# A change to a kernel

A Trainium2 kernel in Tile. Each change is traced through the code before it is run; then its result is given, and at the end why.

## The inputs

The reference program's inputs, by name, type and shape:

~~~text
x: float32 [32, 96, 56, 56]
L0_conv_w1: float32 [576, 96, 1, 1]
L0_conv_g1: float32 [576]
L0_conv_b1: float32 [576]
L0_conv_m1: float32 [576]
L0_conv_v1: float32 [576]
L0_conv_w2: float32 [576, 1, 3, 3]
L0_conv_g2: float32 [576]
L0_conv_b2: float32 [576]
L0_conv_m2: float32 [576]
L0_conv_v2: float32 [576]
L0_conv_se_w1: float32 [24, 576, 1, 1]
L0_conv_se_b1: float32 [24]
L0_conv_se_w2: float32 [576, 24, 1, 1]
L0_conv_se_b2: float32 [576]
L0_conv_w3: float32 [96, 576, 1, 1]
L0_conv_g3: float32 [96]
L0_conv_b3: float32 [96]
L0_conv_m3: float32 [96]
L0_conv_v3: float32 [96]
L1_conv_ln_g: float32 [2, 96]
L1_conv_ln_b: float32 [2, 96]
L1_conv_in_w: float32 [2, 96, 384]
L1_conv_conv_w: float32 [2, 192, 4]
L1_conv_conv_b: float32 [2, 192]
L1_conv_xproj_w: float32 [2, 192, 38]
L1_conv_dt_w: float32 [2, 6, 192]
L1_conv_dt_b: float32 [2, 192]
L1_conv_A_log: float32 [2, 192, 16]
L1_conv_Dp: float32 [2, 192]
L1_conv_out_w: float32 [2, 192, 96]
L1_conv_gp_w: float32 [96, 96]
L1_conv_gp_b: float32 [96]
L1_conv_fus_w: float32 [96, 192]
L1_conv_fus_b: float32 [96]
L1_conv_bn_g: float32 [96]
L1_conv_bn_b: float32 [96]
~~~

## The kernel

This version passes the check below.

~~~python
import math
from contextlib import ExitStack
import numpy as np
import concourse.bass as bass
import concourse.tile as tile
from concourse import bass_isa, mybir
from concourse._compat import with_exitstack
from concourse.masks import make_identity
F32 = mybir.dt.float32
AF = mybir.ActivationFunctionType
ALU = mybir.AluOpType
AX = mybir.AxisListType
PSUM = bass.MemoryType.PSUM
DRAM = bass.MemoryType.DRAM
EPS = 1e-5
B, C, H, W = 32, 96, 56, 56
L = H * W
HID, RED = 576, 24
NCT = 5
CTP = [128, 128, 128, 128, 64]
NL, NS, DIN, RANK, KC = 2, 16, 192, 6, 4
LC = 784
HB = LC // 2
LP = 512
NQ = L // LC
RB = HB // W
DG = 8
DB, SN = 32, 4
SG = NS // SN
NB = DIN // 64
NT = 2 * NB * SG
TK = 112
NK = LC // TK
ROUND = 12582912.0
PE_TILES = (0, 1)
FOLD = NCT - 1
SEEN = [(ct, r) for ct in PE_TILES for r in range(4)] + [(ct, 0) for ct in range(NCT) if ct not in PE_TILES]
NSEE = len(SEEN)
G1, B1, M1, V1, G2, B2, M2, V2, SEB2, TAP = 0, 1, 2, 3, 4, 5, 6, 7, 8, 9
NHP = TAP + 9
G3, B3, M3, V3, GPB, FUSB, BNG, BNB, LNG, LNB = 0, 1, 2, 3, 4, 5, 6, 7, 8, 10
NCP = 12
@with_exitstack
def conv_mamba_kernel(ctx, tc, a, out):
    nc = tc.nc
    v, s, g, pe, sp = nc.vector, nc.scalar, nc.gpsimd, nc.tensor, nc.sync
    const = ctx.enter_context(tc.tile_pool(name="const", bufs=1))
    dram = ctx.enter_context(tc.tile_pool(name="dram", bufs=1, space=DRAM))
    def halves(ap):
        return ap.rearrange("p (a l) -> p a l", a=2)
    x1d = [out[b] for b in range(B)]
    pred = [dram.tile([C, L], F32, name=f"pred{b}", tag=f"pred{b}") for b in range(B)]
    def load(name, shape):
        t = const.tile(list(shape), F32, name=name, tag=name)
        sp.dma_start(t, a[name])
        return t
    cp = load("cp", [C, NCP])
    epsc = const.tile([128, 1], F32, name="epsc", tag="epsc")
    v.memset(epsc, EPS)
    gpw = load("gpw", [C, C])
    fusw = load("fusw", [C, 2, C])
    g2 = const.tile([C, B], F32, name="g2", tag="g2")
    stats = const.tile([C, 2, B * NQ * 2], F32, name="stats", tag="stats")
    pivot = const.tile([C, 1], F32, name="pivot", tag="pivot")
    def bn_fold(pool, gam, bet, mean, var, p, n, name):
        inv = pool.tile([p, n], F32, name=f"inv{name}", tag=f"inv{name}")
        sh = pool.tile([p, n], F32, name=f"sh{name}", tag=f"sh{name}")
        s.activation(inv, var, AF.Sqrt, bias=epsc[:p])
        v.reciprocal(inv, inv)
        v.tensor_mul(inv, inv, gam)
        v.tensor_mul(sh, mean, inv)
        v.tensor_sub(sh, bet, sh)
        return inv, sh
    with ExitStack() as ph:
        wts = ph.enter_context(tc.tile_pool(name="l0w", bufs=1))
        small = ph.enter_context(tc.tile_pool(name="l0s", bufs=2))
        xin = ph.enter_context(tc.tile_pool(name="l0x", bufs=3))
        hp3 = ph.enter_context(tc.tile_pool(name="l0hp", bufs=1))
        hid = ph.enter_context(tc.tile_pool(name="l0h", bufs=13))
        xo = ph.enter_context(tc.tile_pool(name="l0o", bufs=2))
        dps = ph.enter_context(tc.tile_pool(name="l0d", bufs=4, space=PSUM))
        mm = ph.enter_context(tc.tile_pool(name="mm", bufs=2, space=PSUM))
        def banks(name):
            return mm.tile([128, 2, 512], F32, name=name, tag="mm")
        def loadw(name, shape):
            t = wts.tile(list(shape), F32, name=name, tag=name)
            sp.dma_start(t, a[name])
            return t
        def wtile(name, shape):
            return wts.tile(list(shape), F32, name=name, tag=name)
        NPER = 3 + C + RED
        per = wtile("per", [128, NCT, NPER])
        w3, sew1 = per[:, :, 3 : 3 + C], per[:, :, 3 + C :]
        hp = loadw("hp", [128, NCT, NHP])
        w1 = loadw("w1", [C, HID])
        sp.dma_start(w3, a["w3"])
        sp.dma_start(sew1, a["sew1"])
        sew2 = loadw("sew2", [RED, NCT, 128])
        seb1 = loadw("seb1", [RED, 1])
        def fake_quant(w, p, shape, name):
            mx = small.tile([p, 1], F32, name=f"mx{name}", tag=f"mx{name}", bufs=1)
            sc = small.tile([p, 1], F32, name=f"sc{name}", tag=f"sc{name}", bufs=1)
            rs = small.tile([p, 1], F32, name=f"rs{name}", tag=f"rs{name}", bufs=1)
            q = small.tile([p, *shape], F32, name=f"q{name}", tag=f"q{name}", bufs=1)
            axis = AX.X if len(shape) == 1 else AX.XY
            v.tensor_reduce(mx, w, axis, ALU.max, apply_absolute_value=True)
            g.partition_all_reduce(sc, mx, p, bass_isa.ReduceOp.max)
            v.tensor_scalar(sc, sc, 1.0 / 127.0, None, ALU.mult)
            v.reciprocal(rs, sc)
            v.tensor_scalar(q, w, rs, None, ALU.mult)
            v.tensor_scalar(q, q, ROUND, ROUND, ALU.add, ALU.subtract)
            v.tensor_scalar(q, q, sc, None, ALU.mult)
            v.tensor_sub(q, q, w)
            v.tensor_add(w, w, q)
        xs, maps, h2s, pools, se = {}, {}, {}, {}, {}
        def load_x(b):
            if b < B:
                xs[b] = xin.tile([C, L], F32, name=f"x{b}", tag="x")
                sp.dma_start(xs[b], a["x"][b])
        load_x(0)
        load_x(1)
        fake_quant(w1, C, [HID], "w1")
        fake_quant(hp[:, :, TAP : TAP + 9], 128, [NCT, 9], "w2")
        fake_quant(w3, 128, [NCT, C], "w3")
        inv1, sh1 = bn_fold(wts, hp[:, :, G1], hp[:, :, B1], hp[:, :, M1], hp[:, :, V1], 128, NCT, "1")
        inv2, sh2 = bn_fold(wts, hp[:, :, G2], hp[:, :, B2], hp[:, :, M2], hp[:, :, V2], 128, NCT, "2")
        inv3, sh3 = bn_fold(wts, cp[:, G3 : G3 + 1], cp[:, B3 : B3 + 1], cp[:, M3 : M3 + 1], cp[:, V3 : V3 + 1], C, 1, "3")
        for o, t in enumerate((inv2, sh2, hp[:, :, SEB2])):
            v.tensor_copy(per[:, :, o], t)
        turn = wtile("turn", [128, NSEE, NPER])
        for e, (ct, r) in enumerate(SEEN):
            if ct == FOLD:
                parts = [(slice(h * 64, h * 64 + 64), slice(0, 64)) for h in range(2)]
            elif r == 0:
                parts = [(slice(0, 128), slice(0, 128))]
            else:
                parts = [(slice(r * 32, 128), slice(0, 128 - r * 32)), (slice(0, r * 32), slice(128 - r * 32, 128))]
            for rows, src in parts:
                sp.dma_start(turn[rows, e], per[src, ct])
        tinv, tsh, tseb = (turn[:, :, o : o + 1] for o in range(3))
        tw3, tsew1 = turn[:, :, 3 : 3 + C], turn[:, :, 3 + C :]
        def folded(name, t):
            to = wtile(name, [128, t.shape[-1]])
            for h in range(2):
                sp.dma_start(to[h * 64 : h * 64 + 64], t[:64])
            return to
        finv = folded("finv", inv1[:, FOLD : FOLD + 1])
        fsh = folded("fsh", sh1[:, FOLD : FOLD + 1])
        ftap = folded("ftap", hp[:, FOLD, TAP : TAP + 9])
        tsew2 = wtile("tsew2", [RED, NSEE, 128])
        for e, (ct, r) in enumerate(SEEN):
            for q in range(4):
                src = q % 2 * 32 if ct == FOLD else (q - r) % 4 * 32
                v.tensor_copy(tsew2[:, e, q * 32 : q * 32 + 32], sew2[:, ct, src : src + 32])
        eye0 = wtile("eye0", [128, 128])
        make_identity(nc, eye0)
        eye32 = wtile("eye32", [128, 32])
        v.tensor_reduce(eye32, eye0.rearrange("p (g m) -> p m g", m=32), AX.X, ALU.add)
        diag = wtile("diag", [128, len(PE_TILES), 9, 32])
        for n, ct in enumerate(PE_TILES):
            for t in range(9):
                v.tensor_scalar(diag[:, n, t, :], eye32, hp[:, ct, TAP + t : TAP + t + 1], None, ALU.mult)
        NHB = 3
        hpad = []
        for i in range(NHB):
            t = hp3.tile([128, H + 2, W + 2], F32, name=f"hpad{i}", tag=f"hpad{i}")
            v.memset(t, 0.0)
            hpad.append(t)
        hfold = hp3.tile([128, H // 2 + 2, W + 2], F32, name="hfold", tag="hfold")
        v.memset(hfold, 0.0)
        def expand(b, ct, qs):
            if not 0 <= b < B:
                return
            p = CTP[ct]
            if qs[0] == 0:
                maps[b, ct] = hpad[len(maps) % NHB]
            hb = maps[b, ct]
            for q in qs:
                ps = banks(f"c1_{b}_{ct}_{q}")
                for k in range(2):
                    c0 = q * LC + k * HB
                    pe.matmul(ps[:p, k, :HB], w1[:, ct * 128 : ct * 128 + p], xs[b][:, c0 : c0 + HB], start=True, stop=True)
                r0 = 1 + q * 2 * RB
                s.activation(
                    hb[:p, r0 : r0 + 2 * RB, 1 : W + 1].rearrange("p (a r) w -> p a r w", a=2),
                    ps[:p, :, :HB].rearrange("p a (r w) -> p a r w", w=W),
                    AF.Silu, bias=sh1[:p, ct : ct + 1], scale=inv1[:p, ct : ct + 1],
                )
        def expand_fold(b):
            if not 0 <= b < B:
                return
            w = w1[:, FOLD * 128 : FOLD * 128 + 64]
            for m in range(2):
                ps = banks(f"cf_{b}_{m}")
                for k in range(2):
                    for h in range(2):
                        c0 = h * 2 * LC + m * LC + k * HB
                        pe.matmul(ps[h * 64 : h * 64 + 64, k, :HB], w, xs[b][:, c0 : c0 + HB], start=True, stop=True)
                r0 = 1 + m * 2 * RB
                s.activation(
                    hfold[:, r0 : r0 + 2 * RB, 1 : W + 1].rearrange("p (a r) w -> p a r w", a=2),
                    ps[:, :, :HB].rearrange("p a (r w) -> p a r w", w=W), AF.Silu, bias=fsh, scale=finv,
                )
            ps = banks(f"ch_{b}")
            for h in range(2):
                r, row = slice(h * 64, h * 64 + 64), H // 2 - h
                pe.matmul(ps[r, 0, :W], w, xs[b][:, row * W : row * W + W], start=True, stop=True)
            for h in range(2):
                r = slice(h * 64, h * 64 + 64)
                s.activation(hfold[r, 0 if h else H // 2 + 1, 1 : W + 1], ps[r, 0, :W], AF.Silu, bias=fsh[r], scale=finv[r])
        def h2(b, ct, half):
            t = h2s[b, ct, half] = hid.tile([128, 4, HB], F32, name=f"h2_{b}_{ct}_{half}", tag="h2")
            return t
        def pooled(b, ct, r, half):
            if b not in pools:
                pools[b] = small.tile([128, 2, NSEE], F32, name=f"pool{b}", tag="pool", bufs=3)
            return pools[b][:, half, SEEN.index((ct, r)) : SEEN.index((ct, r)) + 1]
        def taps_pe(b, ct, half):
            if not 0 <= b < B:
                return
            n, hb = PE_TILES.index(ct), maps[b, ct]
            ps = [dps.tile([128, 512], F32, name=f"dw_{b}_{ct}_{half}_{r}", tag="dw") for r in range(4)]
            for t in range(9):
                dy, dx = divmod(t, 3)
                for r in range(4):
                    r0 = half * (H // 2) + r * RB + dy
                    for gr in range(4):
                        src, to = slice(gr * 32, gr * 32 + 32), (gr + r) % 4 * 32
                        pe.matmul(
                            ps[r][to : to + 32, :HB], diag[src, n, t, :], hb[src, r0 : r0 + RB, dx : dx + W],
                            start=t == 0, stop=t == 8, skip_group_check=True,
                        )
            to = h2(b, ct, half)
            for r in range(4):
                e = SEEN.index((ct, r))
                s.activation(
                    to[:, r, :], ps[r][:, :HB], AF.Silu, bias=tsh[:, e], scale=tinv[:, e], accum_out=pooled(b, ct, r, half)
                )
        def taps_dve(b, ct, half, ts):
            if not 0 <= b < B:
                return
            p, hb = CTP[ct], maps[b, ct]
            if ts[0] == 0:
                h2(b, ct, half)
            acc = h2s[b, ct, half][:p].rearrange("p r (y w) -> p (r y) w", w=W)
            for t in ts:
                dy, dx = divmod(t, 3)
                r0 = half * (H // 2) + dy
                src = hb[:p, r0 : r0 + H // 2, dx : dx + W]
                tap = hp[:p, ct, TAP + t : TAP + t + 1]
                if t == 0:
                    v.tensor_scalar(acc, src, tap, None, ALU.mult)
                else:
                    v.scalar_tensor_tensor(acc, src, tap, acc, ALU.mult, ALU.add)
        def taps_fold(b, ts):
            if not 0 <= b < B:
                return
            if ts[0] == 0:
                h2(b, FOLD, 0)
            acc = h2s[b, FOLD, 0].rearrange("p r (y w) -> p (r y) w", w=W)
            for t in ts:
                dy, dx = divmod(t, 3)
                src, tap = hfold[:, dy : dy + H // 2, dx : dx + W], ftap[:, t : t + 1]
                if t == 0:
                    v.tensor_scalar(acc, src, tap, None, ALU.mult)
                else:
                    v.scalar_tensor_tensor(acc, src, tap, acc, ALU.mult, ALU.add)
        def silu_dve(b, ct, half):
            if not 0 <= b < B:
                return
            e = SEEN.index((ct, 0))
            t = h2s[b, ct, half]
            s.activation(t, t, AF.Silu, bias=tsh[:, e], scale=tinv[:, e], accum_out=pooled(b, ct, 0, half))
        def squeeze(b):
            if not 0 <= b < B:
                return
            d = se[b] = {}
            hsum = d["hsum"] = small.tile([128, NSEE], F32, name=f"hsum{b}", tag="hsum")
            pool = pools.pop(b)
            v.tensor_add(hsum[:, : NSEE - 1], pool[:, 0, : NSEE - 1], pool[:, 1, : NSEE - 1])
            v.tensor_copy(hsum[:, NSEE - 1 :], pool[:, 0, NSEE - 1 :])
        def excite1(b):
            if not 0 <= b < B:
                return
            d = se[b]
            p1 = banks(f"se1_{b}")
            for e in range(NSEE):
                pe.matmul(p1[:RED, 0, 0:1], tsew1[:, e, :], d["hsum"][:, e : e + 1], start=e == 0, stop=e == NSEE - 1)
            s1 = d["s1"] = small.tile([RED, 1], F32, name=f"s1_{b}", tag="s1")
            s.activation(s1, p1[:RED, 0, 0:1], AF.Silu, bias=seb1, scale=1.0 / L)
        def excite2(b):
            if not 0 <= b < B:
                return
            d = se[b]
            p2 = banks(f"se2_{b}")
            for e in range(NSEE):
                pe.matmul(p2[:, 0, e : e + 1], tsew2[:, e, :], d["s1"], start=True, stop=True)
            gate = d["gate"] = small.tile([128, NSEE], F32, name=f"gate{b}", tag="gate")
            v.tensor_add(gate, tseb.rearrange("p e o -> p (e o)"), p2[:, 0, :NSEE])
            s.activation(gate, gate, AF.Sigmoid)
        def gated_w3(b):
            if not 0 <= b < B:
                return
            w3s = se[b]["w3s"] = small.tile([128, NSEE, C], F32, name=f"w3s{b}", tag="w3s", bufs=1)
            v.tensor_mul(w3s, tw3, se[b]["gate"].unsqueeze(2).to_broadcast([128, NSEE, C]))
            se[b]["xsum"] = small.tile([C, NQ], F32, name=f"xsum{b}", tag="xsum")
        def project(b, half):
            if not 0 <= b < B:
                return
            w3s = se[b]["w3s"]
            for q in (2 * half, 2 * half + 1):
                ps = banks(f"c3_{b}_{q}")
                for k in range(2):
                    r = 2 * (q - 2 * half) + k
                    for ct in range(NCT):
                        e = SEEN.index((ct, r if ct in PE_TILES else 0))
                        p = slice(half * 64, half * 64 + 64) if ct == FOLD else slice(0, 128)
                        h = h2s[b, ct, 0 if ct == FOLD else half]
                        pe.matmul(ps[:C, k, :HB], w3s[p, e, :], h[p, r, :], start=ct == 0, stop=ct == NCT - 1)
                x1 = se[b]["x1", q] = xo.tile([C, LC], F32, name=f"x1_{b}_{q}", tag="x1")
                s.activation(halves(x1), ps[:C, :, :HB], AF.Identity, bias=sh3, scale=inv3)
                g.tensor_add(x1, x1, xs[b][:, q * LC : (q + 1) * LC])
                sp.dma_start(x1d[b][:, q * LC : (q + 1) * LC], x1)
        def sum_x(b, half):
            if not 0 <= b < B:
                return
            for q in (2 * half, 2 * half + 1):
                v.tensor_reduce(se[b]["xsum"][:, q : q + 1], se[b].pop(("x1", q)), AX.X, ALU.add)
            if half == 1:
                xm = se[b]["xm"] = small.tile([C, 1], F32, name=f"xmean{b}", tag="xmean")
                v.tensor_reduce(xm, se[b]["xsum"], AX.X, ALU.add)
        def global_branch(b):
            if not 0 <= b < B:
                return
            d = se.pop(b)
            p3 = banks(f"gp_{b}")
            pe.matmul(p3[:C, 0, 0:1], gpw, d["xm"], start=True, stop=True)
            gp = small.tile([C, 1], F32, name=f"gp{b}", tag="gp")
            s.activation(gp, p3[:C, 0, 0:1], AF.Relu, bias=cp[:, GPB : GPB + 1], scale=1.0 / L)
            pe.matmul(p3[:C, 1, 0:1], fusw[:, 1, :], gp, start=True, stop=True)
            s.activation(g2[:, b : b + 1], p3[:C, 1, 0:1], AF.Identity, bias=cp[:, FUSB : FUSB + 1])
            xs.pop(b)
        P0, P1 = PE_TILES
        D0, D1 = (ct for ct in range(NCT) if ct not in PE_TILES and ct != FOLD)
        with tc.manual_schedule():
            expand(0, D0, range(4))
            expand(0, P0, range(4))
            for b in range(B + 1):
                silu_dve(b - 1, FOLD, 0)
                taps_dve(b, D0, 0, range(3))
                taps_pe(b, P0, 0)
                squeeze(b - 1)
                taps_dve(b, D0, 0, range(3, 5))
                excite1(b - 1)
                taps_pe(b, P0, 1)
                excite2(b - 1)
                taps_dve(b, D0, 0, range(5, 9))
                expand(b, D1, range(4))
                gated_w3(b - 1)
                silu_dve(b, D0, 0)
                taps_dve(b, D0, 1, range(7))
                project(b - 1, 0)
                taps_dve(b, D0, 1, range(7, 9))
                sum_x(b - 1, 0)
                taps_dve(b, D1, 0, range(6))
                silu_dve(b, D0, 1)
                project(b - 1, 1)
                load_x(b + 2)
                expand(b, P1, range(4))
                taps_dve(b, D1, 0, range(6, 9))
                sum_x(b - 1, 1)
                taps_dve(b, D1, 1, range(9))
                silu_dve(b, D1, 0)
                taps_pe(b, P1, 0)
                expand_fold(b)
                global_branch(b - 1)
                taps_pe(b, P1, 1)
                taps_fold(b, range(9))
                silu_dve(b, D1, 1)
                expand(b + 1, D0, range(4))
                expand(b + 1, P0, range(4))
    with ExitStack() as ph:
        wts = ph.enter_context(tc.tile_pool(name="l1w", bufs=1))
        dpool = ph.enter_context(tc.tile_pool(name="l1da", bufs=2, space=PSUM))
        cpool = ph.enter_context(tc.tile_pool(name="l1c", bufs=1, space=PSUM))
        ypool = ph.enter_context(tc.tile_pool(name="l1y", bufs=1, space=PSUM))
        pp = ph.enter_context(tc.tile_pool(name="l1p", bufs=2, space=PSUM))
        udram = ph.enter_context(tc.tile_pool(name="l1u", bufs=3, space=DRAM))
        init = ExitStack()
        once = init.enter_context(tc.tile_pool(name="l1i", bufs=1))
        def loadw(name, shape, pool=wts, by=sp):
            t = pool.tile(list(shape), F32, name=name, tag=name)
            by.dma_start(t, a[name])
            return t
        def bank(name):
            return pp.tile([128, 512], F32, name=name, tag="p")
        def wt(shape, tag, bufs, n):
            return work.tile(shape, F32, name=f"{tag}_{n}", tag=tag, bufs=bufs)
        cen = loadw("cen", [C, C])
        mean1 = loadw("mean1", [C, 1])
        inw = loadw("inw", [C, NL, 2 * DIN], once)
        oww = loadw("outw", [C, NL, 2, C], once)
        dpc = loadw("dp", [C, NL, 2, KC + 3], once)
        eye = wts.tile([128, 128], F32, name="eye", tag="eye")
        make_identity(nc, eye)
        rel = wts.tile([128, DB], F32, name="rel", tag="rel")
        v.tensor_reduce(rel, eye.rearrange("p (m s) -> p m s", s=SN), AX.X, ALU.add)
        def pieces():
            for k, c, o, hc, c0 in ((0, 64, 0, 0, 0), (1, DB, 0, 0, 64), (1, DB, DB, 1, 0), (2, 64, 0, 1, DB)):
                for h in range(2):
                    yield slice(h * 64 + o, h * 64 + o + c), k, h, slice(c0, c0 + c), hc
        outw = wts.tile([128, NL, NB, C], F32, name="outw", tag="outwb")
        dp = wts.tile([128, NL, NB, 2], F32, name="dp", tag="dpb")
        for to, k, h, src, hc in pieces():
            sp.dma_start(outw[to, :, k, :], a["outw"][src, :, hc, :])
            s.dma_start(dp[to, :, k, :], a["dp"][src, :, hc, KC + 1 : KC + 3])
        araw = loadw("acol", [128, NL, NT], once, s)
        move = once.tile([128, SG, DG, SN], F32, name="move", tag="move")
        v.tensor_copy(move, eye.rearrange("p (j s d) -> p j d s", j=SG, s=SN))
        acol = wts.tile([128, SG, NL, 2 * NB], F32, name="acol", tag="acolb")
        ps = bank("acol")
        for j in range(SG):
            for m in range(DB // DG):
                pe.matmul(
                    ps[m * 32 : m * 32 + 32, j * NL * 2 * NB : (j + 1) * NL * 2 * NB], move[:, j].rearrange("p d s -> p (d s)"),
                    araw[:, :, m :: DB // DG], start=True, stop=True,
                )
        s.activation(acol, ps[:, : SG * NL * 2 * NB].rearrange("p (j i t) -> p j i t", j=SG, i=NL), AF.Exp)
        v.tensor_scalar(acol, acol, -1.0, None, ALU.mult)
        wz = wts.tile([C + 1, NL, DIN], F32, name="wz", tag="wz")
        wx = wts.tile([C + 1, NL, KC, DIN], F32, name="wx", tag="wx")
        lnb = once.tile([C, NL, C + 1], F32, name="lnb", tag="lnb")
        v.memset(lnb, 0.0)
        inx = once.tile([C + 1, NL, DIN], F32, name="inx", tag="inx")
        for i in range(NL):
            v.tensor_copy(lnb[:, i, C : C + 1], cp[:, LNB + i : LNB + i + 1])
            ps = bank(f"lnb_{i}")
            pe.matmul(ps[: C + 1, : 2 * DIN], lnb[:, i, :], inw[:, i, :], start=True, stop=True)
            v.tensor_copy(inx[C : C + 1, i, :], ps[C : C + 1, :DIN])
            v.tensor_copy(wz[C : C + 1, i, :], ps[C : C + 1, DIN : 2 * DIN])
            gain = cp[:, LNG + i : LNG + i + 1]
            v.tensor_scalar(inx[:C, i, :], inw[:, i, :DIN], gain, None, ALU.mult)
            v.tensor_scalar(wz[:C, i, :], inw[:, i, DIN:], gain, None, ALU.mult)
            for h in range(2):
                cols = slice(h * C, h * C + C)
                ps = bank(f"cw_{i}_{h}")
                for o in range(KC + 1):
                    to = ps[: C + 1, o * C : o * C + C]
                    pe.matmul(to, dpc[:, i, h, o : o + 1].to_broadcast([C, C + 1]), eye[:C, :C], start=True, stop=True)
                v.tensor_mul(
                    wx[:, i, :, cols], ps[: C + 1, : KC * C].rearrange("p (o m) -> p o m", o=KC),
                    inx[:, i, cols].unsqueeze(1).to_broadcast([C + 1, KC, C]),
                )
                last_tap = wx[C : C + 1, i, KC - 1, cols]
                v.tensor_add(last_tap, last_tap, ps[C : C + 1, KC * C : KC * C + C])
        wbc = wts.tile([128, NL, NB, 64], F32, name="wbc", tag="wbc")
        g.memset(wbc, 0.0)
        wd = wts.tile([128, NL, NB, 64], F32, name="wd", tag="wd")
        g.memset(wd, 0.0)
        dd = wts.tile([128, NL, NB, 64], F32, name="dd", tag="dd")
        for to, k, h, src, hc in pieces():
            sp.dma_start(wbc[to, :, k, : 2 * NS], a["xpw"][src, :, hc, RANK:])
            s.dma_start(wbc[to, :, k, 2 * NS : 2 * NS + RANK], a["xpw"][src, :, hc, :RANK])
        for h in range(2):
            for i in range(NL):
                to = wd[h * 64 + 2 * NS : h * 64 + 2 * NS + RANK, i, :, :]
                s.dma_start(to, a["dtw"][:, i, :].rearrange("r (k m) -> r k m", k=NB))
        outt = once.tile([C, DIN], F32, name="outt", tag="outt")
        for h in range(2):
            ps = bank(f"outt_{h}")
            pe.matmul(ps[:C, :C], oww[:, NL - 1, h, :], eye[:C, :C], start=True, stop=True)
            v.tensor_copy(outt[:, h * C : h * C + C], ps[:C, :C])
        for i in range(NL):
            for k in range(NB):
                for h in range(2):
                    r = slice(h * 64, h * 64 + 64)
                    v.tensor_scalar(dd[r, i, k, :], eye[r, r], dp[r, i, k, 1:2], None, ALU.mult)
        for k in range(NB):
            ps = bank(f"wf_{k}")
            for h in range(2):
                r = slice(h * 64, h * 64 + 64)
                pe.matmul(ps[r, :C], outt[:, k * 64 : k * 64 + 64], fusw[:, 0, :], start=True, stop=True)
            v.tensor_copy(outw[:, NL - 1, k, :], ps[:, :C])
        state = [wts.tile([128, NT], F32, name=f"state{i}", tag=f"state{i}") for i in range(NL)]
        xn = wts.tile([C + 1, KC - 1 + LC], F32, name="xn", tag="xn")
        g.memset(xn[C : C + 1, :], 1.0)
        tails = [wts.tile([C + 1, KC - 1], F32, name=f"tail{i}", tag=f"tail{i}") for i in range(NL)]
        init.close()
        work = ph.enter_context(tc.tile_pool(name="l1", bufs=1))
        MAIN = "natural_log_exp_and_others"
        nch = B * NQ
        TURNS = (range(NK - NK // 2), range(NK - NK // 2, NK))
        units = [(0, 0), (1, 0)]
        for c in range(2, nch):
            units += [(c, 0), (c - 2, 1)]
        units += [(nch - 2, 1), (nch - 1, 1)]
        data = [{} for _ in units]
        seqs = {}
        def through(t, func):
            s.activation(t, t, func)
            s.preload_act_table_set(MAIN)
        both = [slice(h * 64, h * 64 + 64) for h in range(2)]
        def cols(h):
            return slice(h * HB, h * HB + HB)
        def prepare(n):
            c, i = units[n]
            b, q = divmod(c, NQ)
            d = data[n]
            def load():
                if i == 0:
                    seqs[c, 0] = wt([C, LC], "seq0", 3, n)
                    sp.dma_start(seqs[c, 0], x1d[b][:, q * LC : (q + 1) * LC])
            def center(h):
                ps = d["cen", h] = bank(f"cen_{n}_{h}")
                pe.matmul(ps[:C, :HB], cen, seqs[c, i][:, cols(h)], start=True, stop=True)
            def square(h):
                if h == 0:
                    d["sq"] = wt([C, LC], "sq", 1, n)
                s.activation(d["sq"][:, cols(h)], d["cen", h][:C, :HB], AF.Square)
            def variance():
                ps = d["var"] = bank(f"var_{n}")
                for k in range(NK):
                    pe.matmul(ps[:TK, k : k + 1], d["sq"][:, k * TK : (k + 1) * TK], mean1, start=True, stop=True)
            def root():
                va = d["va"] = wt([TK, NK], "va", 1, n)
                rs = d["rs"] = d["var"][:TK, 16 : 16 + NK]
                s.activation(va, d["var"][:TK, :NK], AF.Identity, bias=epsc[:TK])
                s.activation(rs, va, AF.Ln)
                s.activation(rs, rs, AF.Exp, scale=-0.5)
                if q > 0:
                    s.copy(xn[:, : KC - 1], tails[i])
            def newton(step):
                va, rs = d["va"], d["rs"]
                if step == 0:
                    d["nw"] = wt([TK, NK], "nw", 1, n)
                    v.scalar_tensor_tensor(d["nw"], rs, -0.5, va, ALU.mult, ALU.mult)
                if step == 1:
                    v.tensor_mul(d["nw"], d["nw"], rs)
                if step == 2:
                    to = wt([TK, NK], "rs", 1, n)
                    v.scalar_tensor_tensor(to, d["nw"], 1.5, rs, ALU.add, ALU.mult)
                    d["rs"] = to
                    if q == 0:
                        g.memset(xn[:, : KC - 1], 0.0)
            def turn(m):
                ps = d["ct", m] = bank(f"ct_{n}_{m}")
                for k in TURNS[m]:
                    o = (k - TURNS[m][0]) * C
                    pe.matmul(ps[:TK, o : o + C], seqs[c, i][:, k * TK : (k + 1) * TK], cen, start=True, stop=True)
            def normalise(m):
                if m == 0:
                    d["xt"] = wt([TK, NK, C], "xt", 1, n)
                for k in TURNS[m]:
                    o = (k - TURNS[m][0]) * C
                    s.activation(d["xt"][:, k, :], d["ct", m][:TK, o : o + C], AF.Copy, scale=d["rs"][:, k : k + 1])
            def turn_back(h):
                ps = d["xn", h] = bank(f"xn_{n}_{h}")
                for k in range(NK):
                    lo, hi = max(k * TK, h * HB), min((k + 1) * TK, h * HB + HB)
                    if lo < hi:
                        pe.matmul(
                            ps[:C, lo - h * HB : hi - h * HB], d["xt"][:, k, :],
                            eye[:TK, lo - k * TK : hi - k * TK], start=True, stop=True,
                        )
            def normal(h):
                to = xn[:C, KC - 1 + h * HB : KC - 1 + h * HB + HB]
                s.copy(to, d["xn", h][:C, :HB])
            def trail():
                if q + 1 < NQ:
                    s.copy(tails[i], xn[:, LC:])
            def conv(k, taps):
                if taps[0] == 0:
                    d["xs", k] = bank(f"xs_{n}_{k}")
                for o in taps:
                    for h in range(2):
                        pe.matmul(
                            d["xs", k][h * 64 : h * 64 + 64, :HB], wx[:, i, o, k * 64 : k * 64 + 64],
                            xn[:, o + h * HB : o + h * HB + HB], start=o == 0, stop=o == KC - 1,
                        )
            def keep(tag, bufs, ps, k):
                if k == 0:
                    d[tag] = wt([128, NB, HB], tag, bufs, n)
                if tag == "dl":
                    s.activation(d[tag][:, k, :], d[ps, k][:, :HB], AF.Identity, bias=dp[:, i, k, 0:1])
                else:
                    s.copy(d[tag][:, k, :], d[ps, k][:, :HB])
            def gate(k):
                ps = d["zp", k] = bank(f"z_{n}_{k}")
                for h in range(2):
                    pe.matmul(
                        ps[h * 64 : h * 64 + 64, :HB], wz[:, i, k * 64 : k * 64 + 64],
                        xn[:, KC - 1 + h * HB : KC - 1 + h * HB + HB], start=True, stop=True,
                    )
            def project_bc():
                ps = d["bcp"] = bank(f"bc_{n}")
                for k in range(NB):
                    for r in both:
                        pe.matmul(ps[r, :HB], wbc[r, i, k], d["xc"][r, k, :], start=k == 0, stop=k == NB - 1)
            def store_bc():
                bc = d["bcs"] = wt([128, HB], "bcs", 1, n)
                s.copy(bc, d["bcp"][:, :HB])
                d["bc"] = udram.tile([2 * NS, LC], F32, name=f"bcd_{n}", tag="bcd")
                for h in range(2):
                    sp.dma_start(d["bc"][:, cols(h)], bc[h * 64 : h * 64 + 2 * NS, :])
            def project_dt(k):
                ps = d["dtp", k] = bank(f"dt_{n}_{k}")
                for r in both:
                    pe.matmul(ps[r, :HB], wd[r, i, k, :], d["bcs"][r, :], start=True, stop=True)
            def spread(tag, t, ks):
                if tag not in d:
                    d[tag] = udram.tile([DIN, LC], F32, name=f"{tag}d_{n}", tag=f"{tag}d")
                for h in range(2):
                    to = d[tag][:, cols(h)].rearrange("(k m) l -> m k l", k=NB)
                    sp.dma_start(to[:, ks], t[h * 64 : h * 64 + 64, ks])
            def softplus():
                through(d["dl"], AF.Softplus)
                spread("delta", d["dl"], slice(0, NB))
            def bring_x(k):
                d["up", k] = bank(f"up_{n}_{k}")
                s.copy(d["up", k][:, :HB], d["xc"][:, k])
            def input_u(k):
                if k == NB - 1:
                    d["us"] = wt([128, NB, HB], "us", 1, n)
                    g.tensor_mul(d["us"][:, k], d["dl"][:, k], d["xc"][:, k])
                    return
                v.tensor_mul(d["us"][:, k], d["dl"][:, k], d["up", k][:, :HB])
                spread("u", d["us"], slice(0, 1) if k == 0 else slice(1, NB))
            late, then = (9, 4) if n in (3, len(units) - 1) else (0, 0)
            steps = [(-4, load)]
            for h in range(2):
                steps += [(-1 + h + late, lambda h=h: center(h)), (-1 + 1 + h + late, lambda h=h: square(h))]
            steps += [(-1 + 2 + late, variance), (-1 + 3 + late, root), *[(t + late, lambda m=m: newton(m)) for m, t in enumerate((2, 2, 3))]]
            for h in range(2):
                steps += [(7 + h + then, lambda h=h: turn(h)), (8 + h + then, lambda h=h: normalise(h))]
                steps += [(9 + h + then, lambda h=h: turn_back(h)), (10 + h + then, lambda h=h: normal(h))]
            steps += [(11 + 3 + then, trail)]
            for k in range(NB):
                t = (12, 14, 16)[k] + then
                steps += [(t, lambda k=k: conv(k, (0, 1))), (t + 1, lambda k=k: conv(k, (2, 3)))]
                steps += [((14, 16, 18)[k] + then, lambda k=k: keep("xc", 3, "xs", k))]
            steps += [(18.5 + then, lambda: through(d["xc"], AF.Silu)), (20 + then, project_bc), (21 + then, store_bc)]
            for k in range(NB):
                steps += [((17, 19, 21)[k] + then, lambda k=k: gate(k)), ((18, 20, 22)[k] + then, lambda k=k: keep("z", 3, "zp", k))]
                steps += [((22, 22, 23)[k] + then, lambda k=k: project_dt(k)), ((23, 23, 24)[k] + then, lambda k=k: keep("dl", 1, "dtp", k))]
            steps += [(26.5 + then, lambda: through(d["z"], AF.Silu)), (34.5 + then, softplus), (35 + then, lambda: input_u(NB - 1))]
            steps += [(34 + then, lambda: bring_x(0)), (36 + then, lambda: input_u(0))]
            steps += [(38 + then, lambda: bring_x(1)), (39 + then, lambda: input_u(1))]
            return steps
        def finish(n):
            c, i = units[n]
            b, q = divmod(c, NQ)
            d = data[n]
            def project(k):
                if k is None:
                    old = seqs.pop((c, i))
                    through = eye[:C, :C] if i + 1 < NL else fusw[:, 0, :]
                    for h in range(2):
                        d["o", h] = bank(f"o_{n}_{h}")
                        pe.matmul(d["o", h][:C, :HB], through, old[:, cols(h)], start=True, stop=False)
                    return
                for h in range(2):
                    r = slice(h * 64, h * 64 + 64)
                    pe.matmul(d["o", h][:C, :HB], outw[r, i, k, :], d["z"][r, k, :], start=False, stop=k == NB - 1)
            def store(h):
                if i + 1 < NL:
                    if h == 0:
                        seqs[c, i + 1] = wt([C, LC], f"seq{i + 1}", 3, n)
                    s.copy(seqs[c, i + 1][:, cols(h)], d["o", h][:C, :HB])
                    return
                if h == 0:
                    d["pre"] = wt([C, LC], "pre", 1, n)
                at = 2 * c + h
                s.activation(
                    d["pre"][:, cols(h)], d["o", h][:C, :HB], AF.Identity, bias=g2[:, b : b + 1],
                    accum_out=stats[:, 0, at : at + 1],
                )
                if at == 0:
                    s.activation(pivot, stats[:, 0, 0:1], AF.Copy, scale=-1.0 / HB)
                squares = wt([C, HB], "squares", 1, at)
                s.activation(squares, d["pre"][:, cols(h)], AF.Square, bias=pivot, accum_out=stats[:, 1, at : at + 1])
            def count():
                if i + 1 == NL:
                    sp.dma_start(pred[b][:, q * LC : (q + 1) * LC], d["pre"])
                data[n] = {}
            return [
                (4, lambda: [project(k) for k in (None, 0, 1)]), (5, lambda: project(2)),
                (6, lambda: store(0)), (7, lambda: store(1)), (8, count),
            ]
        LAG = 5
        def place(t):
            k, r = divmod(t, 2 * SG)
            return k, r // 2, r % 2
        def fetch(at, tags):
            n, t = divmod(at, NT)
            if not 0 <= n < len(units):
                return
            k, j, p = place(t)
            d = data[n]
            for tag in tags:
                if tag in ("delta", "u"):
                    if j == 0:
                        if p == 0:
                            d[tag, k] = wt([128, 2, LC], f"{tag}b", 2, f"{n}_{t}")
                        to = d[tag, k][:, p, :]
                        c0 = DB * (2 * k + p)
                        sp.dma_start(to, d[tag][c0 : c0 + DB, :].unsqueeze(1).to_broadcast([DB, SN, LC]))
                elif k == 0 and p == 0:
                    to = d[tag, j] = wt([128, LC], tag, 4 if tag == "B" else 5, f"{n}_{t}")
                    c0 = "BC".index(tag) * NS + j * SN
                    sp.dma_start(to, d["bc"][c0 : c0 + SN, :].unsqueeze(0).to_broadcast([DB, SN, LC]))
        das, bxs, hhs, hcs, cps, yps = {}, {}, {}, {}, {}, {}
        def decay(at):
            n, t = divmod(at, NT)
            i, d = units[n][1], data[n]
            k, j, p = place(t)
            das[at] = dpool.tile([128, 2 * 512], F32, name=f"da_{at}", tag="da")
            s.activation(das[at][:, :LC], d["delta", k][:, p, :], AF.Exp, scale=acol[:, j, i, 2 * k + p : 2 * k + p + 1])
        def bring(at):
            n, t = divmod(at, NT)
            k, j, p = place(t)
            if p == 1:
                cps[at] = cpool.tile([128, LP], F32, name=f"cp_{at}", tag="cp")
                s.copy(cps[at], data[n]["C", j][:, :LP])
        def beside(x):
            return x.unsqueeze(1).to_broadcast([128, 2, x.shape[-1]])
        def inject(at):
            n, t = divmod(at, NT)
            k, j, p = place(t)
            if p == 0:
                bx = wt([128, 2, LC], "bx", 3, at)
                g.tensor_mul(bx, data[n]["u", k], beside(data[n]["B", j]))
                for p in range(2):
                    bxs[at + p] = bx[:, p, :]
        def scan(at):
            n, t = divmod(at, NT)
            (c, i), d = units[n], data[n]
            k, j, p = place(t)
            if p == 0:
                hhs[at] = wt([128, 2, LC], "hh", 3, at)
                hcs[at] = wt([128, 2, LC], "hc", 4, at)
            v.tensor_tensor_scan(
                hhs[at - p][:, p, :], das.pop(at)[:, :LC], bxs.pop(at), state[i][:, t : t + 1] if c % NQ else 0.0,
                ALU.mult, ALU.add,
            )
        def product(at):
            if place(at % NT)[2] == 1:
                v.tensor_mul(hcs[at - 1][:, :, :LP], hhs[at - 1][:, :, :LP], beside(cps.pop(at)))
        def rest(at):
            n, t = divmod(at, NT)
            k, j, p = place(t)
            if p == 1:
                g.tensor_mul(hcs[at - 1][:, :, LP:], hhs[at - 1][:, :, LP:], beside(data[n]["C", j][:, LP:]))
        def save(at):
            n, t = divmod(at, NT)
            c, i = units[n]
            if place(t)[2] == 1:
                hh = hhs.pop(at - 1)
                if c % NQ + 1 < NQ:
                    s.copy(state[i][:, t - 1 : t + 1], hh[:, :, LC - 1])
        def reduce(at):
            n, t = divmod(at, NT)
            i, d = units[n][1], data[n]
            k, j, p = place(t)
            if p == 0:
                return
            if j == 0:
                yps[k] = ypool.tile([128, 512], F32, name=f"y_{n}_{k}", tag="y")
                for r in both:
                    pe.matmul(yps[k][r, :HB], dd[r, i, k, :], d["xc"][r, k, :], start=True, stop=False, skip_group_check=True)
            hc = hcs.pop(at - 1)
            for h in range(2):
                for p in range(2):
                    r0 = h * 64 + p * DB
                    pe.matmul(
                        yps[k][r0 : r0 + DB, :HB], rel, hc[:, p, h * HB : h * HB + HB],
                        start=False, stop=j == SG - 1, skip_group_check=True,
                    )
        def gated(at):
            n, t = divmod(at, NT)
            k, j, p = place(t)
            if j == SG - 1 and p == 1:
                d = data[n]
                v.tensor_mul(d["z"][:, k, :], d["z"][:, k, :], yps.pop(k)[:, :HB])
        total = len(units) * NT
        todo, early = {}, {}
        for n in reversed(range(len(units))):
            for t, step in prepare(n):
                (todo if t % 1 == 0 else early).setdefault((n - 2) * NT + math.ceil(t), []).append(step)
            for t, step in finish(n):
                todo.setdefault((n + 1) * NT + t, []).append(step)
        s.preload_act_table_set(MAIN)
        with tc.manual_schedule():
            for at in range(min(todo), total + NT):
                if 0 <= at + 4 < total:
                    inject(at + 4)
                if 0 <= at + 1 < total:
                    decay(at + 1)
                if 0 <= at < total:
                    bring(at)
                for step in early.get(at, ()):
                    step()
                if 0 <= at - LAG - 1 < total:
                    gated(at - LAG - 1)
                if 0 <= at < total:
                    scan(at)
                if 0 <= at - 1 < total:
                    product(at - 1)
                if 0 <= at - 2 < total:
                    save(at - 2)
                if 0 <= at < total:
                    rest(at)
                if 0 <= at - LAG < total:
                    reduce(at - LAG)
                for step in todo.get(at, ()):
                    step()
                fetch(at + 8, ("delta", "u", "C"))
                fetch(at + 9, ("B",))
    with ExitStack() as ph:
        last = ph.enter_context(tc.tile_pool(name="last", bufs=6))
        one = ph.enter_context(tc.tile_pool(name="last1", bufs=1))
        mv = one.tile([C, 2], F32, name="mv", tag="mv")
        off = one.tile([C, 1], F32, name="off", tag="off")
        v.tensor_reduce(mv, stats, AX.X, ALU.add)
        v.tensor_scalar(mv, mv, 1.0 / (B * L), None, ALU.mult)
        v.tensor_add(off, mv[:, 0:1], pivot)
        v.tensor_mul(off, off, off)
        v.tensor_sub(mv[:, 1:2], mv[:, 1:2], off)
        inv, sh = bn_fold(one, cp[:, BNG : BNG + 1], cp[:, BNB : BNB + 1], mv[:, 0:1], mv[:, 1:2], C, 1, "bn")
        for b in range(B):
            pre = last.tile([C, L], F32, name=f"lp{b}", tag="lp")
            sp.dma_start(pre, pred[b])
            s.activation(pre, pre, AF.Identity, bias=sh, scale=inv)
            g.dma_start(out[b], pre, accum_op=ALU.add, max_dma_last_dim=4 * L // 2)
def _layout(inp):
    f = {k: np.asarray(x) for k, x in inp.items()}
    l0 = {k[len("L0_conv_"):]: x for k, x in f.items() if k.startswith("L0_conv_")}
    l1 = {k[len("L1_conv_"):]: x for k, x in f.items() if k.startswith("L1_conv_")}
    def tiles(x):
        x = x.reshape(HID, -1)
        x = np.concatenate([x, np.zeros((NCT * 128 - HID, x.shape[1]), x.dtype)])
        return x.reshape(NCT, 128, -1).transpose(1, 0, 2)
    hidden = ["g1", "b1", "m1", "v1", "g2", "b2", "m2", "v2", "se_b2", "w2"]
    chans = [l0[k] for k in ("g3", "b3", "m3", "v3")] + [l1[k] for k in ("gp_b", "fus_b", "bn_g", "bn_b")]
    din = np.concatenate([l1["conv_w"]] + [l1[k][:, :, None] for k in ("conv_b", "dt_b", "Dp")], axis=2)
    at = np.arange(128)
    sel = np.zeros((C, NT // 2, 128), np.float32)
    for j in range(NT // 2):
        sel[DG * j + at % DG, j, at] = 1.0
    arrays = {
        "x": f["x"].reshape(B, C, L),
        "hp": np.concatenate([tiles(l0[k]) for k in hidden], axis=2),
        "w1": l0["w1"].reshape(HID, C).T,
        "w3": tiles(l0["w3"].reshape(C, HID).T),
        "sew1": tiles(l0["se_w1"].reshape(RED, HID).T),
        "sew2": tiles(l0["se_w2"]).transpose(2, 1, 0),
        "seb1": l0["se_b1"][:, None],
        "cp": np.concatenate([np.stack(chans, axis=1), l1["ln_g"].T, l1["ln_b"].T], axis=1),
        "gpw": l1["gp_w"].T,
        "fusw": l1["fus_w"].reshape(C, 2, C).transpose(2, 1, 0),
        "inw": l1["in_w"].transpose(1, 0, 2),
        "xpw": l1["xproj_w"].reshape(NL, 2, C, -1).transpose(2, 0, 1, 3),
        "dtw": l1["dt_w"].transpose(1, 0, 2),
        "outw": l1["out_w"].reshape(NL, 2, C, C).transpose(2, 0, 1, 3),
        "dp": din.reshape(NL, 2, C, -1).transpose(2, 0, 1, 3),
        "acol": l1["A_log"].reshape(NL, NT, DG, NS).transpose(3, 2, 0, 1).reshape(128, NL, NT),
        "cen": np.eye(C, dtype=np.float32) - np.float32(1.0 / C),
        "mean1": np.full((C, 1), 1.0 / C, np.float32),
        "eyek": np.eye(TK, dtype=np.float32),
        "sel": sel,
        "rel": sel.transpose(2, 1, 0),
    }
    return {k: np.ascontiguousarray(x) for k, x in arrays.items()}
def kernel(**inputs):
    import concourse.bacc as _bacc
    from concourse.bass_utils import run_bass_kernel_spmd as _run
    nc = _bacc.Bacc("TRN2", target_bir_lowering=False, num_devices=1)
    arrays, aps = {}, {}
    for name, x in _layout(inputs).items():
        arrays[f"in_{name}_dram"] = x
        aps[name] = nc.dram_tensor(f"in_{name}_dram", x.shape, mybir.dt.from_np(x.dtype), kind="ExternalInput").ap()
    out = nc.dram_tensor("out_0_dram", (B, C, L), F32, kind="ExternalOutput").ap()
    with tile.TileContext(nc) as tc:
        conv_mamba_kernel(tc, aps, out)
    r = _run(nc, [arrays], core_ids=[0])
    return r.results[0]["out_0_dram"].reshape(B, C, H, W)
~~~

## The check

Each version is built for the chip and then run in the instruction-level simulator with its race detector on. The run must end, and the outputs must be finite and agree with the reference within bounds. A version can fail by a data race, a semaphore race, a deadlock, NaN or inf, wrong values, a read of memory that it has not written, or a refusal by the build. The simulator fills memory that was never written with NaN and refuses most reads of bytes that still belong to an earlier tile. Tile gives a tile its slot at its first write; tiles of one tag take their slots in the order in which the code first writes them, while other ready work may be reordered; a deadlock over slots is found when the kernel is built. The race detector takes semaphore waits and drains, with what follows from them, as order. Queue order serves between TensorE's matmuls and transposes, except in the row-tile case below; on another engine it does not order a compute instruction's write after an earlier compute instruction's read, whatever the distance. It also counts as data races, when nothing orders them, two engines on one PSUM bank and 32-partition quadrant, reads included; two matmuls from different row tiles of one tiling mode into one bank and quadrant; and two Pool instructions in which different Q7 cores both read or both write the same 16 partitions, the cores being counted from each operand's start partition. A wait on an engine's compute instruction covers its earlier compute instructions. Most reads of SBUF or PSUM bytes last written under another tensor's name are refused, padding included.

## Change 1, to the kernel above

~~~diff
--- before.py
+++ after.py
@@ -635,16 +635,16 @@
                 steps += [(9 + h + then, lambda h=h: turn_back(h)), (10 + h + then, lambda h=h: normal(h))]
             steps += [(11 + 3 + then, trail)]
             for k in range(NB):
-                t = (12, 14, 16)[k] + then
+                t = (12, 14, 17)[k] + then
                 steps += [(t, lambda k=k: conv(k, (0, 1))), (t + 1, lambda k=k: conv(k, (2, 3)))]
-                steps += [((14, 16, 18)[k] + then, lambda k=k: keep("xc", 3, "xs", k))]
-            steps += [(18.5 + then, lambda: through(d["xc"], AF.Silu)), (20 + then, project_bc), (21 + then, store_bc)]
+                steps += [((15, 17, 19)[k] + then, lambda k=k: keep("xc", 3, "xs", k))]
+            steps += [(19.5 + then, lambda: through(d["xc"], AF.Silu)), (21 + then, project_bc), (22 + then, store_bc)]
             for k in range(NB):
-                steps += [((17, 19, 21)[k] + then, lambda k=k: gate(k)), ((18, 20, 22)[k] + then, lambda k=k: keep("z", 3, "zp", k))]
-                steps += [((22, 22, 23)[k] + then, lambda k=k: project_dt(k)), ((23, 23, 24)[k] + then, lambda k=k: keep("dl", 1, "dtp", k))]
+                steps += [((18, 20, 22)[k] + then, lambda k=k: gate(k)), ((19, 21, 23)[k] + then, lambda k=k: keep("z", 3, "zp", k))]
+                steps += [((24, 25, 25)[k] + then, lambda k=k: project_dt(k)), ((25, 26, 26)[k] + then, lambda k=k: keep("dl", 1, "dtp", k))]
             steps += [(26.5 + then, lambda: through(d["z"], AF.Silu)), (34.5 + then, softplus), (35 + then, lambda: input_u(NB - 1))]
             steps += [(34 + then, lambda: bring_x(0)), (36 + then, lambda: input_u(0))]
-            steps += [(38 + then, lambda: bring_x(1)), (39 + then, lambda: input_u(1))]
+            steps += [(39 + then, lambda: bring_x(1)), (40 + then, lambda: input_u(1))]
             return steps
         def finish(n):
             c, i = units[n]
~~~

### Trace

1. The hunk, line by line.
- `conv(2)` moves from t=16 to 17. The three `keep("xc")` move to 15, 17, 19.
- The SiLU over `xc` moves to 19.5, `project_bc` to 21, `store_bc` to 22.
- `gate` moves to 18, 20, 22 and `keep("z")` to 19, 21, 23.
- `project_dt` moves from 22, 22, 23 to 24, 25, 25. `keep("dl")` moves to 25, 26, 26.
- `bring_x(1)` moves to 39 and `input_u(1)` to 40.

No shape or operand changes. What is touched is the order on the queues, the tags `xc`, `z`, `dl`, `bcs`, `us`, and the PSUM tag `p`, `bufs=2`.

2. Data order in one unit. `keep("xc")` k=2 at 19 precedes `through(d["xc"])`, which runs early at 20, then `project_bc` at 21. `store_bc` at 22 fills `bcs`, read at 24 and 25. The last `keep("dl")` at 26 precedes softplus at 34.5. Every read still follows its write; closed.

3. Are single-slot tags or `xn` reused too soon? NT = 2·3·4 = 24. `dl` is first written at 25, last read at 40, and next written at 49. `bcs` runs from 22 to 25, next at 46. `xn` is read by `gate` until 22; the next unit's `root` writes it at 26. With `then` = 4, unit 3's last `gate` is at 26, but it reads from column `KC - 1` on, while `root` and the memset write only `[:, : KC - 1]`. Closed by those column ranges.

4. Does `u` arrive before its fetch? `fetch(at + 8, ...)` reads `u` for k=0 at local 40 and k=1 at local 48. `input_u(0)` is at 36 (40 with `then`, ahead of the fetch in the loop body) and `input_u(1)` at 40 (44). Closed.

5. Tag `p` in an ordinary unit, local time, two slots.
- At 14: `xs0`, `xs1`. At 15: `keep` frees `xs0`, then `bring_x(1)` takes that slot. At 17: `input_u(1)` (16) and `keep` (17) have freed room for `xs2`. At 18: `zp0`.
- At 22: `bcp` is freed by `store_bc` and `zp2` enters.
- At 24 (next unit's 0): `cen1`, `dt0`. At 25: `var`, then `dt1` after `keep` frees `dt0`, then `dt2` as a third tile.

Does `dt2` hang? It can wait for `dt1`'s `keep` on ScalarE at 26, whose input was already issued on TensorE. ScalarE's `decay` and `root` before it need nothing behind `dt2`. It is a delay only. `finish` begins at 28, after 26, so ordinary units close.

6. The shifted unit: `late, then = (9, 4) if n in (3, len(units) - 1)`. For n=3, `project_dt` falls at 28, 29, 29 and `keep("dl")` at 29, 30, 30. Keys: `(n - 2) * NT + t` gives 52, 53, 53 and 53, 54, 54. `finish(1)` has key `(n + 1) * NT + t` = 48 + t: `project(None, 0, 1)` at 52, `project(2)` at 53, `store(0)` at 54, `store(1)` at 55. They meet. Before the change the three `project_dt` were at 50, 50, 51, ahead of `finish(1)`.

7. What is the order within a key? `for n in reversed(range(len(units)))` appends unit 3 before unit 1.
- at=52: `project_dt(0)` writes `dt0`; then unit 1 starts `o0` and `o1`, both with `stop=False`. `var` and `zp2` were freed at 51. `o1` is a third tile and waits for `dt0`.
- at=53: ScalarE's `keep("dl")` for k=0 frees `dt0`. It needs nothing behind `o1`: the `gated(47)` at 53 uses `reduce(47)`, issued at 52 ahead of the todo steps. So `o1` takes that slot.
- TensorE's next todo writes at 53 are `project_dt(1)` and `project_dt(2)`, and only after them unit 1's `project(2)`.

8. Can `dt1` get a slot? Both slots hold `o0` and `o1`. `o0` is released after `store(0)` reads it, and that read needs the closing matmul with `stop=k == NB - 1`, issued by `project(2)`. That matmul stands behind `project_dt(1)` on TensorE. The Trainium skill's TensorE page states that matmuls start and complete in program order; only weight loads are pulled ahead. `tc.manual_schedule()` encloses the loop, and step 7's list order fixes this sequence. `dt1` waits for `o0`, and `o0` waits for work behind `dt1`: a cycle.

9. Could another tile free a slot? `pp` has `bufs=2`, and each `o` still has a matmul and a store to come. No. The last unit, also with `then` = 4, meets the `finish` three units before it in the same way.

10. Forecast: data order and single-slot tags hold, and ordinary units only stall briefly. Unit 3 against `finish(1)` closes a wait cycle over the two slots of tag `p`, on every schedule that keeps the written order. The build should report a deadlock.

Verdict before the run: it deadlocks (chance of passing: 3 in 100).

### Result

The version deadlocked.

~~~text
DeadlockException: Deadlock detected!
Tile dt_3_1_29209 (needed by I-29210, InstMatmult from kernel.py::608) is waiting for a slot of tag 'p' of pool 'l1p' (bufs=2); all of that tag's slots are held by o_1_0_29191, o_1_1_29193.
If the tiles on a line above must be live at the same time, raise bufs= for their tag or give some of them another tag.
  line 882, in kernel: with tile.TileContext(nc) as tc:
~~~

## Trying a fix

Steps 6 to 8 found it: `dt_3_1` waits while `o_1_0` and `o_1_1` hold both slots of `p`. The same slip awaits unit 4: `bring_x(0)` of unit 3, key 62, finds `xs0` and `xs1` held, and `keep("xc")` stands behind it on ScalarE, key 63.

~~~diff
--- before.py
+++ after.py
@@ -642,7 +642,7 @@
             for k in range(NB):
                 steps += [((18, 20, 22)[k] + then, lambda k=k: gate(k)), ((19, 21, 23)[k] + then, lambda k=k: keep("z", 3, "zp", k))]
-                steps += [((24, 25, 25)[k] + then, lambda k=k: project_dt(k)), ((25, 26, 26)[k] + then, lambda k=k: keep("dl", 1, "dtp", k))]
+                steps += [((24, 25, 25)[k] + then // 2, lambda k=k: project_dt(k)), ((25, 26, 26)[k] + then // 2, lambda k=k: keep("dl", 1, "dtp", k))]
             steps += [(26.5 + then, lambda: through(d["z"], AF.Silu)), (34.5 + then, softplus), (35 + then, lambda: input_u(NB - 1))]
-            steps += [(34 + then, lambda: bring_x(0)), (36 + then, lambda: input_u(0))]
+            steps += [(34 + then + then // 4, lambda: bring_x(0)), (36 + then, lambda: input_u(0))]
             steps += [(39 + then, lambda: bring_x(1)), (40 + then, lambda: input_u(1))]
             return steps
~~~

Shifted `project_dt` falls at 26, 27, 27, after `store_bc` in the list, and the last `keep("dl")` at key 52 precedes `o0`. `bring_x(0)` falls at key 63, behind the `keep("xc")` that frees `xs0`, and before `input_u(0)` at 64. Ordinary units keep their changed times. The new risk is key 50: `zp2` waits beside `var` and `dt0`, but VectorE's last `newton` at 51 frees `var` without work behind `zp2`. A pass is likely. Chance of passing: 88 in 100.

The patched version passed the check.

The pass confirms that both edits together build and keep the check's values, though the patched version was not run on a chip. The patch cures the slot cycle for the check. It gives up two of the four `then` steps on shifted `project_dt` and `keep("dl")`. The `bring_x(0)` hunk was not tested alone, so its need rests on the code's order; `keep("xc")` for k=0 at 14 was another place.

## Why change 1 failed

An instruction that waits for a slot must not stand, on its engine's queue, ahead of work that the release of that slot needs; where the release needs nothing behind it, the wait is only a delay. The rule comes from the code's written order under `tc.manual_schedule()`, with the program order of matmuls from the Trainium skill's TensorE page. Before the change, unit 3's `project_dt` keys were 50, 50, 51, so all three tiles were allocated before `finish(1)` opened its accumulations.

On a chip. The build stops while the instructions are being ordered, so no program exists and nothing reaches a chip.

The trace in hindsight. The forecast of a deadlock was right, and steps 6 to 8 decided it.

Step 9 is false where it says the last unit "meets the `finish` three units before it": (n - 2)·24 + 28 equals (m + 1)·24 + 4 at m = n - 2, so it is two units before, as with 3 and 1. The claim that the last unit also deadlocks was not run, since the build stopped at unit 3.

Step 5's claim, repeated in step 10, that ordinary units only stall is likely for units 0 to 2, as no earlier unit was reported. By the code's order it is false for unit 4, which follows the shifted unit 3: the change moved its `keep("xc")` for k=0 to 15, behind unit 3's `bring_x(0)` on ScalarE. The build stopped before that second cycle, so no run showed it.

To carry over. When steps move in a software pipeline, recompute their keys for the units with extra offsets (`late`, `then`) and for the units that overlap them. On each engine's queue, check whether the first write of a new tile of a full tag now stands ahead of work that the release of a slot needs, such as a closing matmul on TensorE or a copy out of PSUM on ScalarE.
